# A change to a kernel

A Trainium2 kernel in raw Bass. Each change is traced through the code before it is run; then its result is given, and at the end why.

## The inputs

From the reference program:

~~~python
kernel_name = 'mk_adaln_d1_jaxref_r4_b3b721'
_drawn_inputs = setup_inputs
def setup_inputs(seed: int=0):
    np.random.seed(seed)
    _w = jnp.asarray
    def _L0_attn_setup():
        import jax, jax.numpy as jnp
        import numpy as np
        NUM_HEADS = 16
        NEG = -1000000000.0
        def _split_heads(t, h):
            *lead, s, hd = t.shape
            return jnp.swapaxes(t.reshape(*lead, s, h, hd // h), -3, -2)
        key = jax.random.key(seed)
        ks = jax.random.split(key, 5)
        B, S, D = (4, 512, 256)
        scale = 1.0 / np.sqrt(D)
        return {'x': jax.random.normal(ks[0], (B, S, D), dtype=jnp.float32), 'WQ': jax.random.normal(ks[1], (D, D), dtype=jnp.float32) * scale, 'WK': jax.random.normal(ks[2], (D, D), dtype=jnp.float32) * scale, 'WV': jax.random.normal(ks[3], (D, D), dtype=jnp.float32) * scale, 'WO': jax.random.normal(ks[4], (D, D), dtype=jnp.float32) * scale}
    _L0_attn_in = _L0_attn_setup()
    def _L0_ffn_setup():
        import jax, jax.numpy as jnp
        import numpy as np
        NUM_GEMMS = 8
        HIDDEN = 256
        INTER = 1024
        key = jax.random.key(seed)
        k_x, k_w1, k_b1, k_w2, k_b2 = jax.random.split(key, 5)
        x = jax.random.normal(k_x, (8, 512, HIDDEN), dtype=jnp.float32)
        s1 = 1.0 / np.sqrt(HIDDEN)
        s2 = 1.0 / np.sqrt(INTER)
        W1 = jax.random.uniform(k_w1, (NUM_GEMMS, INTER, HIDDEN), jnp.float32, -s1, s1)
        b1 = jax.random.uniform(k_b1, (NUM_GEMMS, INTER), jnp.float32, -s1, s1)
        W2 = jax.random.uniform(k_w2, (NUM_GEMMS, HIDDEN, INTER), jnp.float32, -s2, s2)
        b2 = jax.random.uniform(k_b2, (NUM_GEMMS, HIDDEN), jnp.float32, -s2, s2)
        return {'x': x, 'W1': W1, 'b1': b1, 'W2': W2, 'b2': b2}
    _L0_ffn_in = _L0_ffn_setup()
    _L0_c = _w((lambda *s: np.random.randn(*s).astype(np.float32) * 0.05)(16, 256))
    _L0_wmod = _w((lambda *s: np.random.randn(*s).astype(np.float32) * 0.05)(256, 6 * 256) * 256 ** (-0.5))
    _d = {'L0_attn_x': _L0_attn_in['x'], 'L0_attn_WQ': _L0_attn_in['WQ'], 'L0_attn_WK': _L0_attn_in['WK'], 'L0_attn_WV': _L0_attn_in['WV'], 'L0_attn_WO': _L0_attn_in['WO'], 'L0_ffn_W1': _L0_ffn_in['W1'], 'L0_ffn_b1': _L0_ffn_in['b1'], 'L0_ffn_W2': _L0_ffn_in['W2'], 'L0_ffn_b2': _L0_ffn_in['b2'], 'L0_c': _L0_c, 'L0_wmod': _L0_wmod}
    _x0 = _d['L0_attn_x']
    _d['L0_attn_x'] = jax.random.normal(jax.random.fold_in(jax.random.key(seed), 1), (16, 1024, 256), dtype=_x0.dtype)
    del _x0
    return _d
def setup_inputs(seed=0):
    import zlib
    import numpy as np
    out = dict(_drawn_inputs(seed))
    spreads = {}
    factors = {'L0_ffn_b1': 8.0, 'L0_ffn_b2': 8.0}
    for name, (base, spread) in spreads.items():
        noise = np.random.default_rng([zlib.crc32(name.encode()), seed]).standard_normal(out[name].shape)
        drawn = base * np.exp(spread * noise) if base else spread * noise
        out[name] = jnp.asarray(drawn.astype(out[name].dtype))
    for name, factor in factors.items():
        out[name] = (out[name] * factor).astype(out[name].dtype)
    return out
~~~

## The kernel

This version passes the check below. Parts that the changes do not touch are left out, as marked.

~~~python
from contextlib import ExitStack
import concourse.bass as bass
from concourse import mybir
F32 = mybir.dt.float32
BF16 = mybir.dt.bfloat16
ALU = mybir.AluOpType
ACT = mybir.ActivationFunctionType
AX_X = mybir.AxisListType.X
P = 128
STEPS = 48
UNIT = 12
AHEAD = 18
LAG = 2
RING = 4
WO_AT = [8, 9, 10, 11]
AT_AT = [12, 13, 14, 15]
QK_AT = [16, 17, 18, 20, 21, 22, 23, 24]
CT_AT = [25, 26, 27, 28]
FF_AT = [29, 30, 32, 33]
V_AT = [34, 35, 36, 37]
MT_AT = [7, 19, 31, 43]
def exp_step(k):
    c, j = (0, k) if k < 4 else (1, k - 4)
    diagonal = j >= 4 * c
    width = 512 - 128 * (j - 4 * c) if diagonal else 512
    return c, j, width, diagonal
def max_step(k):
    if k < 4:
# ... lines 29 to 33 left out
def adaln_block(nc, x, wq, wk, wv, wo, w1, b1, w2, b2, cT, wmod, out):
    B, S, D = x.shape
    G, O = w1.shape[0], w1.shape[1]
    NT = S // P
    DH = D // P
    KT = O // P
    EPS = 1e-5
    assert (S, D, NT, DH, KT) == (1024, 256, 8, 2, 8) and B == 2 * G
    qk_dram = nc.dram_tensor("qk_parts", [B, 2, 3, D, S], BF16, kind="Internal").ap()
    nmax_dram = nc.dram_tensor("nmax_parts", [B, 4, 3, 32, P], BF16, kind="Internal").ap()
    den_dram = nc.dram_tensor("denominators", [B, 4, 4, S], F32, kind="Internal").ap()
    rden_dram = nc.dram_tensor("reciprocals", [B, 4, 4, S], F32, kind="Internal").ap()
    gate_dram = nc.dram_tensor("gates", [B, 3 * D], F32, kind="Internal").ap()
    ff_dram = nc.dram_tensor("ff_product", [B, P, DH, D], F32, kind="Internal").ap()
    with ExitStack() as ctx:
        def sb(name, shape, dt=F32):
            return ctx.enter_context(nc.sbuf_tensor(name, shape, dt))
        def ps(name, shape):
            return ctx.enter_context(nc.psum_tensor(name, shape, F32))
        def sem(name):
            return ctx.enter_context(nc.semaphore(name))
# ... lines 55 to 57 left out
        xn = sb("xn", [P, NT, D])
        xres = sb("xres", [P, NT, D])
# ... lines 60 to 103 left out
        x_loaded, c_loaded, w12_loaded = sem("x_loaded"), sem("c_loaded"), [sem("w12_loaded0"), sem("w12_loaded1")]
# ... lines 105 to 110 left out
        a_step, a_normed, aT_ps, aT_ev = (sem(n) for n in ("a_step", "a_normed", "aT_ps", "aT_ev"))
# ... lines 112 to 116 left out
        smax_ps, smax_done, mx_joined, mT_ps, nmax_step, nmax_stored, nmax_loaded = (
            sem(n) for n in ("smax_ps", "smax_done", "mx_joined", "mT_ps", "nmax_step", "nmax_stored", "nmax_loaded"))
# ... lines 119 to 127 left out
        def stand_alone(eng):
            eng.sem_inc(waits_met, 1)
        def any_yet(count):
            return not isinstance(count, int) or count > 0
        block = ctx.enter_context(nc.Block())
        @block.sync
        def _(sp):
            def load_stack(b, g):
                for s in range(4):
                    if any_yet(32 * b + (16 if g < 2 else 32)):
                        sp.wait_ge(qk_stored[s], 32 * b + (16 if g < 2 else 32))
                        stand_alone(sp)
                if any_yet(96 * b - 96 + 24 * (g + 1)):
                    sp.wait_ge(sexp_ps, 96 * b - 96 + 24 * (g + 1))
                    stand_alone(sp)
                for r, (qp, kp) in enumerate([(0, 0), (0, 1), (0, 2), (1, 0), (1, 1), (2, 0)]):
                    for stack, m, part in ((q_stack, 0, qp), (k_stack, 1, kp)):
                        sp.dma_start(
                            stack[16 * r:16 * r + 16, g, :, :],
                            qk_dram[b, m, part, 64 * g:64 * g + 64, :].rearrange("(h d) s -> d h s", d=16),
                        ).then_inc(stack_loaded[g], 16)
            def move_maxima(b, g):
                u = 4 * b + g
                sp.wait_ge(nmax_step, 4 * u + 4)
                stand_alone(sp)
                sp.dma_start(nmax_dram[b, g].rearrange("t r q -> r t q"), nmax[:, :, :]).then_inc(nmax_stored, 16)
                sp.wait_ge(nmax_stored, 16 * u + 16)
                stand_alone(sp)
                if any_yet(24 * u - 72):
                    sp.wait_ge(sexp_ps, 24 * u - 72)
                    stand_alone(sp)
                sp.dma_start(
                    q_stack[96:99, g, :, :].rearrange("p h s -> p (h s)"),
                    nmax_dram[b, g].rearrange("t r q -> t (r q)"),
                ).then_inc(nmax_loaded, 16)
            def store_parts(b, i):
                m, oh, half = (i // 2) % 2, i // 4, i % 2
                sp.wait_ge(qk_low, 8 * b + i + 1)
                stand_alone(sp)
                sp.dma_start(
                    qk_dram[b, m, :, P * oh:P * oh + P, 512 * half:512 * half + 512].rearrange("t p s -> p t s"),
                    parts[:, i % 4, :, :],
                ).then_inc(qk_stored[i % 4], 16)
            def move_output(b, g):
                u = 4 * b + g
                sp.wait_ge(o_copied, 2 * u + 2)
                stand_alone(sp)
                sp.dma_start(den_dram[b, g], o_raw[16:P:32, g % 2, :]).then_inc(den_stored, 16)
                if any_yet(4 * b):
                    sp.wait_ge(wo_ps, 4 * b)
                    stand_alone(sp)
                for h in range(4):
                    at = 64 * (g % 2) + 16 * h
                    sp.dma_start(o_num[at:at + 16, g // 2, :], o_raw[32 * h:32 * h + 16, g % 2, :]
                                 ).then_inc(num_moved[g % 2], 16)
                sp.wait_ge(den_stored, 16 * u + 16)
                stand_alone(sp)
                sp.dma_start(den_cols[:, g % 2, :], den_dram[b, g].rearrange("h (p c) -> (h p) c", c=32)
                             ).then_inc(den_loaded, 16)
            def spread_reciprocals(b, g):
                u = 4 * b + g
                sp.wait_ge(inverted, u + 1)
                stand_alone(sp)
                sp.dma_start(rden_dram[b, g].rearrange("h (p c) -> (h p) c", c=32), den_cols[:, g % 2, :]
                             ).then_inc(rden_stored, 16)
                if any_yet(2 * b):
                    sp.wait_ge(divided, 2 * b)
                    stand_alone(sp)
                sp.wait_ge(rden_stored, 16 * u + 16)
                stand_alone(sp)
                for h in range(4):
                    at = 64 * (g % 2) + 16 * h
                    sp.dma_start(o_rden[at:at + 16, g // 2, :], rden_dram[b, g, h].partition_broadcast(16)
                                 ).then_inc(rden_spread[g % 2], 16)
            def load_x(b):
                if any_yet(4 * b):
                    sp.wait_ge(aT_ps, 4 * b)
                    stand_alone(sp)
                if any_yet(4 * b - 8):
                    sp.wait_ge(cT_ps, 4 * b - 8)
                    stand_alone(sp)
                sp.dma_start(xn[:, :, :], x[b].rearrange("(t p) d -> p t d", p=P)).then_inc(x_loaded, 16)
            def load_c(b):
                if any_yet(4 * b):
                    sp.wait_ge(gated, 4 * b)
                    stand_alone(sp)
                if any_yet(8 * b):
                    sp.wait_ge(biased, 8 * b)
                    stand_alone(sp)
                sp.dma_start(gates[:, :], gate_dram[b].partition_broadcast(P)).then_inc(c_loaded, 16)
                if any_yet(4 * b):
                    sp.wait_ge(ff_ps, 4 * b)
                    stand_alone(sp)
                sp.dma_start(ff_gated[:, :, :], ff_dram[b]).then_inc(c_loaded, 16)
                if any_yet(16 * b):
                    sp.wait_ge(out_stored, 16 * b)
                    stand_alone(sp)
                sp.dma_start(xres[:, :, :], x[b].rearrange("(t p) d -> p t d", p=P)).then_inc(c_loaded, 16)
            def store_out(b):
                sp.wait_ge(ff_done, 4 * b + 4)
                stand_alone(sp)
                sp.dma_start(out[b].rearrange("(t p) d -> p t d", p=P), xres[:, :, :]).then_inc(out_stored, 16)
            def row(b, first, last):
                for n in range(STEPS):
                    if n == 0:
                        if not last:
                            load_x(b + 1)
                        if not first:
                            load_c(b - 1)
                            load_stack(b, 3)
                    if n == 2 and not first:
                        move_output(b - 1, 3)
                    if n - 2 in MT_AT:
                        g = MT_AT.index(n - 2) + 1
                        if g < 4 or not last:
                            move_maxima(b + g // 4, g % 4)
                    if n in (14, 26, 38):
                        move_output(b, (n - 14) // 12)
                    if n % 12 == 4:
                        if n > 4:
                            spread_reciprocals(b, n // 12 - 1)
                        elif not first:
                            spread_reciprocals(b - 1, 3)
                    if n - 3 in QK_AT and not last:
                        store_parts(b + 1, QK_AT.index(n - 3))
                    if n in (24, 30, 40) and not last:
                        load_stack(b + 1, (24, 30, 40).index(n))
                    if n == 36 and not first:
                        store_out(b - 1)
            sp.dma_start(c_sb[:, :, :], cT.rearrange("(h p) b -> p h b", p=P)).then_inc(mod_loaded, 16)
            load_x(0)
            sp.dma_start(wmod_sb, wmod.rearrange("(h p) n -> p h n", p=P)).then_inc(mod_loaded, 16)
            for buf, w in ((wq_sb, wq), (wk_sb, wk), (wv_sb, wv), (wo_sb, wo)):
                sp.dma_start(buf[:, :, :], w.rearrange("(h p) n -> p h n", p=P)).then_inc(x0_weights_loaded, 16)
# ... lines 262 to 268 left out
            load_stack(0, 0)
            load_stack(0, 1)
            for i in range(4, 8):
                store_parts(0, i)
            load_stack(0, 2)
            load_stack(0, 3)
            move_maxima(0, 0)
            sp.wait_ge(mod_ps, 10)
            stand_alone(sp)
            sp.wait_ge(gate_stored, 16)
            stand_alone(sp)
            for s in range(2):
                sp.wait_ge(w12_stored[s], 64 * (G // 2))
                stand_alone(sp)
            row(0, True, False)
            with sp.Fori(1, B - 1) as b:
                row(b, False, False)
            row(B - 1, False, True)
            load_c(B - 1)
            move_output(B - 1, 3)
            spread_reciprocals(B - 1, 3)
            store_out(B - 1)
            sp.wait_ge(out_stored, 16 * B)
            stand_alone(sp)
# ... lines 293 to 299 left out
        def _(pe):
            copied, count = mod_ev, 1
            def misc_copied_by(s, value):
                nonlocal copied, count
                copied, count = s, value
            def scores_for_max(b, n, h):
# ... lines 306 to 312 left out
                nc.tensor.matmul(ps_max[:, h % 2, 0:width], q_stack[0:96, g % 4, h, P * t:P * t + P],
                                 k_stack[0:96, g % 4, h, 512 * half:512 * half + width],
                                 start=True, stop=True).then_inc(smax_ps, 1)
            def scores_for_exp(b, n, pair):
                g, k = divmod(n, UNIT)
# ... lines 318 to 344 left out
            def transpose_normed(b, i, normed, ps_sem, ev_sem):
                half, dh = divmod(i, 2)
                pe.wait_ge(normed, 4 * b + 2 * half + 2)
                pe.wait_ge(copied, count)
                misc_copied_by(ev_sem, 4 * b + i + 1)
                for t in range(4):
                    last = nc.tensor.transpose(ps_misc[:, P * t:P * t + P],
                                               xn[:, 4 * half + t, P * dh:P * dh + P], ident[:, :])
                last.then_inc(ps_sem, 1)
# ... lines 354 to 371 left out
            def project_v(b, i):
                pe.wait_ge(aT_ev, 4 * b + 4)
                pe.wait_ge(copied, count)
                misc_copied_by(v_ev, 4 * b + i + 1)
# ... lines 376 to 382 left out
            def feed_forward(b, i):
                pe.wait_ge(cT_ev, 4 * b + 4)
                pe.wait_ge(gated, 4 * b + 4)
                pe.wait_ge(copied, count)
                misc_copied_by(ff_done, 4 * b + i + 1)
                by_token(i, hT_c, ff_gated, ff_ps)
            def maxima_to_rows(b, g):
# ... lines 390 to 393 left out
                nc.tensor.matmul(ps_misc[0:32, 0:P], mx[:, g % 2, :, :].rearrange("p h t -> p (h t)"), ident[:, :],
                                 start=True, stop=True).then_inc(mT_ps, 1)
            def ff_product(i):
                g, what = divmod(i, 3)
# ... lines 398 to 403 left out
                w1t, w2t = w12[:, g % 2, 0], w12[:, g % 2, 1]
                for kt in range(KT):
                    lhs = w1t[:, kt, P * what:P * what + P] if what < 2 else b1_sb[:, g, kt:kt + 1]
                    dst = ps_exp[0:P if what < 2 else 1, i % 4, 0:D]
                    last = nc.tensor.matmul(dst, lhs, w2t[:, kt, :], start=(kt == 0), stop=(kt == KT - 1))
                last.then_inc(w12_ps, 1)
            def row(b, first, last):
                misc_copied_by(nmax_step, 16 * b + 2)
                for n in range(STEPS):
                    ahead = (n + AHEAD) // UNIT < 4 or not last
                    if ahead:
                        scores_for_max(b, n, 0)
                    scores_for_exp(b, n, 0)
                    if ahead:
                        scores_for_max(b, n, 1)
                    if n >= LAG:
                        values(b, n - LAG)
                    elif not first:
                        values(b - 1, n - LAG + STEPS)
                    if ahead:
                        scores_for_max(b, n, 2)
                    scores_for_exp(b, n, 1)
                    if ahead:
                        scores_for_max(b, n, 3)
                    if n in MT_AT:
                        g = MT_AT.index(n) + 1
                        if g < 4 or not last:
                            maxima_to_rows(b + g // 4, g % 4)
                    if not first:
                        if n in WO_AT:
                            project_out(b - 1, WO_AT.index(n))
                        if n in CT_AT:
                            transpose_normed(b - 1, CT_AT.index(n), c_normed, cT_ps, cT_ev)
                        if n in FF_AT:
                            feed_forward(b - 1, FF_AT.index(n))
                    if not last:
                        if n in AT_AT:
                            transpose_normed(b + 1, AT_AT.index(n), a_normed, aT_ps, aT_ev)
                        if n in QK_AT:
                            project_qk(b + 1, QK_AT.index(n))
                        if n in V_AT:
                            project_v(b + 1, V_AT.index(n))
            pe.wait_ge(mod_loaded, 32)
            pe.wait_ge(silu_step, 3)
# ... lines 448 to 472 left out
            for n in range(AHEAD):
                for h in range(4):
                    scores_for_max(0, n - AHEAD, h)
                ff_product(6 + n)
                if n == UNIT + 1:
                    maxima_to_rows(0, 0)
            pe.wait_ge(w12_ev, 2 * G)
            pe.wait_ge(bias_ev, G)
            pe.wait_ge(gate_step, 5)
            pe.wait_ge(ones_ready, 3)
            row(0, True, False)
            with pe.Fori(1, B - 1) as b:
                row(b, False, False)
            row(B - 1, False, True)
            for n in range(STEPS - LAG, STEPS):
                values(B - 1, n)
            for i in range(4):
                project_out(B - 1, i)
            for i in range(4):
                transpose_normed(B - 1, i, c_normed, cT_ps, cT_ev)
# ... lines 493 to 495 left out
        def _(act):
            def exp(b, n, pair):
                width = exp_step(n % UNIT)[2]
                act.wait_ge(sexp_ps, 96 * b + 2 * n + pair + 1)
                if any_yet(48 * b + n - RING + 1):
                    act.wait_ge(pv_done, 48 * b + n - RING + 1)
                nc.scalar.activation(probs[:, n % RING, 2 * pair:2 * pair + 2, 0:width],
                                     ps_exp[:, 2 * pair:2 * pair + 2, 0:width], ACT.Exp,
                                     scale=0.25).then_inc(exp_done, 1)
            def copy_output(b, n):
                g, k = divmod(n, UNIT)
                c = exp_step(k)[0]
                act.wait_ge(pv_done, 48 * b + n + 1)
                if any_yet(128 * b + 64 * (g // 2)):
                    act.wait_ge(num_moved[g % 2], 128 * b + 64 * (g // 2))
                if any_yet(16 * (4 * b + g - 1)):
                    act.wait_ge(den_stored, 16 * (4 * b + g - 1))
                nc.scalar.copy(o_raw[:, g % 2, 512 * c:512 * c + 512], ps_out[:, :]).then_inc(o_copied, 1)
            def modulate(b, i, ps_sem, ev_sem, mod, hT, mod_ready, free, free_at):
                half, dh = divmod(i, 2)
                act.wait_ge(ps_sem, 4 * b + i + 1)
                act.wait_ge(mod_ready, 3 * b + 2)
                for s, value in zip(free, free_at):
                    if any_yet(value):
                        act.wait_ge(s, value)
                nc.scalar.activation(hT[:, dh, 512 * half:512 * half + 512], ps_misc[:, :], ACT.Identity,
                                     scale=mod[:, 1, dh:dh + 1], bias=mod[:, 0, dh:dh + 1]).then_inc(ev_sem, 1)
            def modulate_a(b, i):
                modulate(b, i, aT_ps, aT_ev, mod_a, hT_a, a_step, (v_ps,), (4 * b,))
            def modulate_c(b, i):
                modulate(b, i, cT_ps, cT_ev, mod_c[:, 2:4, :], hT_c, c_step, (ff_ps,), (4 * b,))
            def high_part(b, i):
                act.wait_ge(qk_ps, 8 * b + i + 1)
                if any_yet(32 * b + 16 * (i // 4)):
                    act.wait_ge(qk_stored[i % 4], 32 * b + 16 * (i // 4))
                nc.scalar.copy(parts[:, i % 4, 0, :], ps_misc[:, :]).then_inc(qk_hi, 1)
                if any_yet(8 * b + i - 1):
                    act.wait_ge(qk_low, 8 * b + i - 1)
                nc.scalar.copy(rest[:, i % 2, :], ps_misc[:, :]).then_inc(qk_copied, 1)
            def middle_part(b, i):
                act.wait_ge(qk_rest, 8 * b + i + 1)
                nc.scalar.copy(parts[:, i % 4, 1, :], rest[:, i % 2, :]).then_inc(qk_mid, 1)
            def copy_v(b, i):
                act.wait_ge(v_ps, 4 * b + i + 1)
                if any_yet(4 * b):
                    act.wait_ge(v_copied, 4 * b)
                nc.scalar.copy(v_row[:, 2 * i:2 * i + 2, :],
                               ps_misc[:, :].rearrange("p (t d) -> p t d", t=2)).then_inc(v_ev, 1)
            def row(b, first, last):
                for n in range(STEPS):
                    exp(b, n, 0)
                    if not last:
                        if n - 1 in AT_AT:
                            modulate_a(b + 1, AT_AT.index(n - 1))
                        if n - 2 in QK_AT:
                            middle_part(b + 1, QK_AT.index(n - 2))
                        if n - 1 in QK_AT:
                            high_part(b + 1, QK_AT.index(n - 1))
                        if n - 1 in V_AT:
                            copy_v(b + 1, V_AT.index(n - 1))
                    if not first and n - 1 in CT_AT:
                        modulate_c(b - 1, CT_AT.index(n - 1))
                    exp(b, n, 1)
                    if (n - LAG) % UNIT in (3, 11):
                        if n >= LAG:
                            copy_output(b, n - LAG)
                        elif not first:
                            copy_output(b - 1, n - LAG + STEPS)
            def product_copy(i):
                g, what = divmod(i, 3)
                act.wait_ge(w12_ps, i + 1)
                if any_yet(64 * (g // 2)):
                    act.wait_ge(w12_stored[g % 2], 64 * (g // 2))
                nc.scalar.copy(ff_out[:, g % 2, what, :], ps_exp[:, i % 4, 0:D]).then_inc(w12_ev, 1)
            act.wait_ge(mod_loaded, 32)
            nc.scalar.activation(c_exp[:, :, :], c_sb[:, :, :], ACT.Exp, scale=-1.0).then_inc(cexp_done, 1)
            for i in range(4):
# ... lines 573 to 575 left out
                middle_part(0, i)
            for i in range(4):
                copy_v(0, i)
            for i in range(3 * G):
                if i % 3 < 2:
                    product_copy(i)
            act.wait_ge(w12_ps, 3 * G)
            for s in range(2):
                act.wait_ge(w12_stored[s], 64 * (G // 2))
            row(0, True, False)
            with act.Fori(1, B - 1) as b:
                row(b, False, False)
            row(B - 1, False, True)
            copy_output(B - 1, STEPS - 1)
            for i in range(4):
                modulate_c(B - 1, i)
        @block.vector
        def _(dve):
            def row_max(b, n, h):
# ... lines 595 to 614 left out
            def split_maxima(b, g, part):
                u = 4 * b + g
                m = ps_misc[0:32, 0:P]
                if part == 0:
                    dve.wait_ge(mT_ps, u + 1)
                    if any_yet(16 * u):
                        dve.wait_ge(nmax_stored, 16 * u)
                    nc.vector.tensor_scalar(nmax[:, 0, :], m, -1.0, None, ALU.mult).then_inc(nmax_step, 1)
                    dve.wait_ge(nmax_step, 4 * u + 1)
                    nc.vector.scalar_tensor_tensor(out=nrest[:, :], in0=m, scalar=-1.0, in1=nmax[:, 0, :],
                                                   op0=ALU.mult, op1=ALU.subtract).then_inc(nmax_step, 1)
                elif part == 1:
                    dve.wait_ge(nmax_step, 4 * u + 2)
                    nc.vector.tensor_copy(nmax[:, 1, :], nrest[:, :]).then_inc(nmax_step, 1)
                else:
                    dve.wait_ge(nmax_step, 4 * u + 3)
                    nc.vector.tensor_tensor(nmax[:, 2, :], nrest[:, :], nmax[:, 1, :],
                                            ALU.subtract).then_inc(nmax_step, 1)
            def norm_stats(s, src, i):
                for t in (2 * i, 2 * i + 1):
                    last = nc.vector.bn_stats(stats[:, s, t, :], src[:, t, :])
                if i == 3:
                    last.then_inc(c_step if s else a_step, 1)
            def norm_mean_var(b, s):
                step, mod = (c_step, mod_c) if s else (a_step, mod_a)
                dve.wait_ge(step, 3 * b + 1)
                if any_yet(4 * b):
                    dve.wait_ge(cT_ev if s else aT_ev, 4 * b)
                stand_alone(dve)
                for t in range(NT):
                    nc.vector.bn_aggr(mean_var[:, s, t, :], stats[:, s, t, :])
                nc.vector.tensor_copy(mod[:, :, :], mod_cols[:, b, :, :]).then_inc(step, 1)
            def norm_add_eps(b, s):
                step = c_step if s else a_step
                dve.wait_ge(step, 3 * b + 2)
                nc.vector.tensor_scalar(rstd[:, s, :], mean_var[:, s, :, 1], EPS, None, ALU.add).then_inc(step, 1)
            def norm_apply(b, s, src, i):
                dve.wait_ge(c_rstd if s else a_rstd, b + 1)
                for t in (2 * i, 2 * i + 1):
                    last = nc.vector.tensor_scalar(xn[:, t, :], src[:, t, :], mean_var[:, s, t, 0:1],
                                                   rstd[:, s, t:t + 1], ALU.subtract, ALU.mult)
                last.then_inc(c_normed if s else a_normed, 1)
            def invert(b, g):
                u = 4 * b + g
                dve.wait_ge(den_loaded, 16 * u + 16)
                nc.vector.reciprocal(den_cols[:, g % 2, :], den_cols[:, g % 2, :]).then_inc(inverted, 1)
            def divide(b, dh):
                for s in range(2):
                    dve.wait_ge(num_moved[s], 128 * b + 128)
                    dve.wait_ge(rden_spread[s], 128 * b + 128)
                nc.vector.tensor_tensor(o_num[:, dh, :], o_num[:, dh, :], o_rden[:, dh, :],
                                        ALU.mult).then_inc(divided, 1)
# ... lines 667 to 672 left out
            def attention_residual(b, i):
                dve.wait_ge(c_loaded, 48 * b + 48)
                add_to_residual(wo_ps, 4 * b + i + 1, i, x1_done)
            def feed_forward_residual(b, i):
                dve.wait_ge(biased, 8 * b + 2 * i + 2)
                add_to_residual(ff_ps, 4 * b + i + 1, i, ff_done)
            def row(b, first, last):
                for n in range(STEPS):
                    ahead = (n + AHEAD) // UNIT < 4 or not last
                    if ahead:
                        row_max(b, n, 0)
                        row_max(b, n, 1)
                    if n - 1 in MT_AT and (n - 1 != MT_AT[3] or not last):
                        g = MT_AT.index(n - 1) + 1
                        split_maxima(b + g // 4, g % 4, 0)
                    if not first:
                        if n - 1 in WO_AT:
                            attention_residual(b - 1, WO_AT.index(n - 1))
                        if n - 1 in FF_AT:
                            feed_forward_residual(b - 1, FF_AT.index(n - 1))
                    if ahead:
                        row_max(b, n, 2)
                        row_max(b, n, 3)
                    if n % UNIT == 4:
                        if n > 4:
                            invert(b, n // UNIT - 1)
                        elif not first:
                            invert(b - 1, 3)
                    if n % UNIT == 5 and (n < 36 or not last):
                        g = n // UNIT + 1
                        join_maxima(b + g // 4, g % 4)
                    for part in (1, 2):
                        if n - part in MT_AT and (n - part != MT_AT[3] or not last):
                            g = MT_AT.index(n - part) + 1
                            split_maxima(b + g // 4, g % 4, part)
                    if not last:
                        if 2 <= n < 6:
                            if n == 2:
                                dve.wait_ge(x_loaded, 16 * b + 32)
                            norm_stats(0, xn, n - 2)
                        if n == 6:
                            norm_mean_var(b + 1, 0)
                        if n == 7:
                            norm_add_eps(b + 1, 0)
                        if 9 <= n < 13:
                            norm_apply(b + 1, 0, xn, n - 9)
                    if not first:
                        if n in (6, 7):
                            divide(b - 1, n - 6)
                        if n - 1 in WO_AT:
                            i = WO_AT.index(n - 1)
                            if any_yet(4 * b - 4 + i + 1):
                                dve.wait_ge(x1_done, 4 * b - 4 + i + 1)
                            norm_stats(1, xres, i)
                        if n == 13:
                            norm_mean_var(b - 1, 1)
                        if n == 14:
                            norm_add_eps(b - 1, 1)
                        if 17 <= n < 21:
                            if not last:
                                dve.wait_ge(aT_ps, 4 * b + 8)
                            norm_apply(b - 1, 1, xres, n - 17)
            dve.wait_ge(cexp_done, 1)
            nc.vector.tensor_scalar(c_exp[:, :, :], c_exp[:, :, :], 1.0, None, ALU.add).then_inc(silu_step, 1)
            dve.wait_ge(silu_step, 1)
            nc.vector.reciprocal(c_exp[:, :, :], c_exp[:, :, :]).then_inc(silu_step, 1)
            dve.wait_ge(silu_step, 2)
            nc.vector.tensor_tensor(c_sb[:, :, :], c_sb[:, :, :], c_exp[:, :, :], ALU.mult).then_inc(silu_step, 1)
            dve.wait_ge(x_loaded, 16)
            for i in range(4):
                norm_stats(0, xn, i)
# ... lines 744 to 778 left out
                    bias_product(2 + n // 3)
                if n == UNIT - 1:
                    join_maxima(0, 0)
                if n == UNIT + 2:
                    for part in range(3):
                        split_maxima(0, 0, part)
            row(0, True, False)
            with dve.Fori(1, B - 1) as b:
                row(b, False, False)
            row(B - 1, False, True)
            invert(B - 1, 3)
            divide(B - 1, 0)
            divide(B - 1, 1)
            for i in range(4):
                attention_residual(B - 1, i)
                if any_yet(4 * (B - 1) + i + 1):
# ... lines 795 to 803 left out
        def _(pool):
            def mask(b, n):
                pool.wait_ge(exp_done, 96 * b + 2 * n + 2)
                stand_alone(pool)
                v = probs[:, n % RING, :, 0:P]
                nc.gpsimd.affine_select(out=v, in_=v, compare_op=ALU.is_ge, fill=0.0, base=0,
                                        pattern=[[0, 4], [1, P]], channel_multiplier=-1).then_inc(masked, 1)
            def copy_values(b, g):
                u = 4 * b + g
                pool.wait_ge(v_ev, 4 * b + 4)
                if any_yet(12 * (u - 1)):
                    pool.wait_ge(pv_done, 12 * (u - 1))
                stand_alone(pool)
                nc.gpsimd.tensor_copy(v_ones[:, g % 2, :, :, 0:16],
                                      v_row[:, :, 64 * g:64 * g + 64].rearrange("p t (h d) -> p t h d", h=4)
                                      ).then_inc(v_copied, 1)
            def inverse_root(b, s):
                pool.wait_ge(c_step if s else a_step, 3 * b + 3)
                nc.gpsimd.tensor_tensor(rstd[:, s, :], rstd[:, s, :], exponent[:, :],
                                        ALU.pow).then_inc(c_rstd if s else a_rstd, 1)
            def rest_of_high(b, i):
                pool.wait_ge(qk_hi, 8 * b + i + 1)
                pool.wait_ge(qk_copied, 8 * b + i + 1)
                nc.gpsimd.tensor_tensor(rest[:, i % 2, :], rest[:, i % 2, :], parts[:, i % 4, 0, :],
                                        ALU.subtract).then_inc(qk_rest, 1)
            def low_part(b, i):
                pool.wait_ge(qk_mid, 8 * b + i + 1)
                nc.gpsimd.tensor_tensor(parts[:, i % 4, 2, :], rest[:, i % 2, :], parts[:, i % 4, 1, :],
                                        ALU.subtract).then_inc(qk_low, 1)
            def gate_weights(b, i):
                w, dh = i // 2, i % 2
                pool.wait_ge(c_loaded, 48 * b + 48)
                if any_yet(4 * b):
                    pool.wait_ge(wo_ps, 4 * b)
                src, dst = ((wo_sb, wo_gated), (ff_gated, ff_gated))[w]
                nc.gpsimd.tensor_tensor(dst[:, dh, :], src[:, dh, :], gates[:, D * w:D * w + D],
                                        ALU.mult).then_inc(gated, 1)
            def gate_bias(b):
                pool.wait_ge(gated, 4 * b + 4)
                nc.gpsimd.tensor_tensor(gates[:, 2 * D:3 * D], gates[:, 2 * D:3 * D], gates[:, D:2 * D],
                                        ALU.mult).then_inc(bias_gated, 1)
            def add_bias(b, i):
                pool.wait_ge(bias_gated, b + 1)
                pool.wait_ge(c_normed, 4 * b + i + 1)
                for t in (2 * i, 2 * i + 1):
                    nc.gpsimd.tensor_tensor(xres[:, t, :], xres[:, t, :], gates[:, 2 * D:3 * D],
                                            ALU.add).then_inc(biased, 1)
            def row(b, first, last):
                for n in range(STEPS):
                    if exp_step(n % UNIT)[3]:
                        mask(b, n)
                    if n == 8 and not last:
                        inverse_root(b + 1, 0)
                    if n == 15 and not first:
                        inverse_root(b - 1, 1)
                    if not first:
                        if n in (1, 2, 3, 4):
                            gate_weights(b - 1, n - 1)
                        if n == 6:
                            gate_bias(b - 1)
                        if 20 <= n < 24:
                            add_bias(b - 1, n - 20)
                    if n % UNIT == 4 and (n < 36 or not last):
                        g = n // UNIT + 1
                        copy_values(b + g // 4, g % 4)
                    if not last:
                        if n - 1 in QK_AT:
                            rest_of_high(b + 1, QK_AT.index(n - 1))
                        if n - 2 in QK_AT:
                            low_part(b + 1, QK_AT.index(n - 2))
# ... lines 874 to 876 left out
            nc.gpsimd.memset(causal[:, :], 0.0).then_inc(const_step, 1)
            pool.wait_ge(const_step, 3)
            nc.gpsimd.affine_select(out=ident[:, :], in_=ident[:, :], compare_op=ALU.not_equal, fill=1.0, base=0,
                                    pattern=[[-1, P]], channel_multiplier=1).then_inc(consts_ready, 1)
            nc.gpsimd.affine_select(out=causal[:, 384:512], in_=causal[:, 384:512], compare_op=ALU.is_ge,
                                    fill=-1.0e30, base=0, pattern=[[-1, P]],
                                    channel_multiplier=1).then_inc(consts_ready, 1)
            pool.wait_ge(consts_ready, 2)
            nc.gpsimd.memset(k_stack[96:99, :, :, :], 1.0).then_inc(ones_ready, 1)
            pool.wait_ge(ones_ready, 1)
            for s in range(2):
                nc.gpsimd.memset(v_ones[:, s, :, :, 16:32], 1.0).then_inc(ones_ready, 1)
            def load_w12(g):
                if any_yet(3 * (g - 1)):
                    pool.wait_ge(w12_ps, 3 * (g - 1))
                for m, w in enumerate((w1, w2)):
                    pool.dma_start(w12[:, g % 2, m], w[g].rearrange("(k p) n -> p k n", p=P)
                                   ).then_inc(w12_loaded[g % 2], 16)
            def store_product(g):
                pool.wait_ge(w12_ev, 2 * g + 2)
                pool.wait_ge(bias_ev, g + 1)
                for b in (2 * g, 2 * g + 1):
                    pool.dma_start(ff_dram[b], ff_out[:, g % 2]).then_inc(w12_stored[g % 2], 16)
                    pool.dma_start(gate_dram[b:b + 1, 2 * D:3 * D], bias_row[:, g % 2, :]).then_inc(w12_stored[g % 2], 16)
            load_w12(0)
            load_w12(1)
            inverse_root(0, 0)
            for i in range(8):
                rest_of_high(0, i)
                low_part(0, i)
            copy_values(0, 0)
            for g in range(G):
                store_product(g)
                if g + 2 < G:
                    load_w12(g + 2)
            row(0, True, False)
            with pool.Fori(1, B - 1) as b:
                row(b, False, False)
            row(B - 1, False, True)
            for i in range(4):
                gate_weights(B - 1, i)
            gate_bias(B - 1)
            inverse_root(B - 1, 1)
            for i in range(4):
                add_bias(B - 1, i)
def kernel(L0_attn_x, L0_attn_WQ, L0_attn_WK, L0_attn_WV, L0_attn_WO, L0_ffn_W1, L0_ffn_b1, L0_ffn_W2, L0_ffn_b2,
# ... lines 923 to 943 left out
    for name, a in laid_out.items():
        a = np.ascontiguousarray(a)
        arrays[f"in_{name}"] = a
        args.append(nc.dram_tensor(f"in_{name}", a.shape, mybir.dt.from_np(a.dtype), kind="ExternalInput").ap())
    out = nc.dram_tensor("out_dram", laid_out["x"].shape, F32, kind="ExternalOutput").ap()
# ... lines 949 to 952 left out
~~~

## The check

Each version is built for the chip and then run in the instruction-level simulator with its race detector on. The run must end, and the outputs must be finite and agree with the reference within bounds. A version can fail by a data race, a semaphore race, a deadlock, NaN or inf, wrong values, a read of memory that it has not written, or a refusal by the build. The simulator fills memory that was never written with NaN and refuses most reads of bytes that still belong to an earlier tile. The race detector takes semaphore waits and drains, with what follows from them, as order. Queue order serves between TensorE's matmuls and transposes, except in the row-tile case below; on another engine it does not order a compute instruction's write after an earlier compute instruction's read, whatever the distance. It also counts as data races, when nothing orders them, two engines on one PSUM bank and 32-partition quadrant, reads included; two matmuls from different row tiles of one tiling mode into one bank and quadrant; and two Pool instructions in which different Q7 cores both read or both write the same 16 partitions, the cores being counted from each operand's start partition. A wait on an engine's compute instruction covers its earlier compute instructions. Most reads of SBUF or PSUM bytes last written under another tensor's name are refused, padding included.

## Change 1, to the kernel above

~~~diff
--- before.py
+++ after.py
@@ -12,13 +12,14 @@
 AHEAD = 18
 LAG = 2
 RING = 4
-WO_AT = [8, 9, 10, 11]
-AT_AT = [12, 13, 14, 15]
-QK_AT = [16, 17, 18, 20, 21, 22, 23, 24]
-CT_AT = [25, 26, 27, 28]
-FF_AT = [29, 30, 32, 33]
-V_AT = [34, 35, 36, 37]
+QK_AT = [0, 1, 2, 3, 4, 5, 12, 13]
+WO_AT = [14, 15, 16, 17]
+CT_AT = [22, 23, 24, 25]
+FF_AT = [26, 27, 28, 29]
+V_AT = [38, 39, 40, 41]
+AT_AT = [42, 44, 45, 46]
 MT_AT = [7, 19, 31, 43]
+STATS_A_AT = [30, 31, 32, 35]
 def exp_step(k):
     c, j = (0, k) if k < 4 else (1, k - 4)
     diagonal = j >= 4 * c
@@ -227,11 +228,11 @@
                 sp.wait_ge(ff_done, 4 * b + 4)
                 stand_alone(sp)
                 sp.dma_start(out[b].rearrange("(t p) d -> p t d", p=P), xres[:, :, :]).then_inc(out_stored, 16)
-            def row(b, first, last):
+            def row(b, first, last, two_more):
                 for n in range(STEPS):
+                    if n == 27 and two_more:
+                        load_x(b + 2)
                     if n == 0:
-                        if not last:
-                            load_x(b + 1)
                         if not first:
                             load_c(b - 1)
                             load_stack(b, 3)
@@ -241,18 +242,17 @@
                         g = MT_AT.index(n - 2) + 1
                         if g < 4 or not last:
                             move_maxima(b + g // 4, g % 4)
-                    if n in (14, 26, 38):
-                        move_output(b, (n - 14) // 12)
-                    if n % 12 == 4:
-                        if n > 4:
-                            spread_reciprocals(b, n // 12 - 1)
-                        elif not first:
-                            spread_reciprocals(b - 1, 3)
+                    if n in (19, 31, 43):
+                        move_output(b, n // UNIT - 1)
+                    if n in (21, 33, 45):
+                        spread_reciprocals(b, n // UNIT - 1)
+                    if n == 4 and not first:
+                        spread_reciprocals(b - 1, 3)
                     if n - 3 in QK_AT and not last:
                         store_parts(b + 1, QK_AT.index(n - 3))
-                    if n in (24, 30, 40) and not last:
-                        load_stack(b + 1, (24, 30, 40).index(n))
-                    if n == 36 and not first:
+                    if n in (18, 26, 38) and not last:
+                        load_stack(b + 1, (18, 26, 38).index(n))
+                    if n == 32 and not first:
                         store_out(b - 1)
             sp.dma_start(c_sb[:, :, :], cT.rearrange("(h p) b -> p h b", p=P)).then_inc(mod_loaded, 16)
             load_x(0)
@@ -272,6 +272,7 @@
                 store_parts(0, i)
             load_stack(0, 2)
             load_stack(0, 3)
+            load_x(1)
             move_maxima(0, 0)
             sp.wait_ge(mod_ps, 10)
             stand_alone(sp)
@@ -280,10 +281,11 @@
             for s in range(2):
                 sp.wait_ge(w12_stored[s], 64 * (G // 2))
                 stand_alone(sp)
-            row(0, True, False)
-            with sp.Fori(1, B - 1) as b:
-                row(b, False, False)
-            row(B - 1, False, True)
+            row(0, True, False, True)
+            with sp.Fori(1, B - 2) as b:
+                row(b, False, False, True)
+            row(B - 2, False, False, False)
+            row(B - 1, False, True, False)
             load_c(B - 1)
             move_output(B - 1, 3)
             spread_reciprocals(B - 1, 3)
@@ -407,8 +409,11 @@
                     dst = ps_exp[0:P if what < 2 else 1, i % 4, 0:D]
                     last = nc.tensor.matmul(dst, lhs, w2t[:, kt, :], start=(kt == 0), stop=(kt == KT - 1))
                 last.then_inc(w12_ps, 1)
-            def row(b, first, last):
-                misc_copied_by(nmax_step, 16 * b + 2)
+            def row(b, first, last, two_more):
+                if last:
+                    misc_copied_by(nmax_step, 16 * b + 2)
+                else:
+                    misc_copied_by(aT_ev, 4 * b + 8)
                 for n in range(STEPS):
                     ahead = (n + AHEAD) // UNIT < 4 or not last
                     if ahead:
@@ -436,9 +441,9 @@
                             transpose_normed(b - 1, CT_AT.index(n), c_normed, cT_ps, cT_ev)
                         if n in FF_AT:
                             feed_forward(b - 1, FF_AT.index(n))
+                    if two_more and n in AT_AT:
+                        transpose_normed(b + 2, AT_AT.index(n), a_normed, aT_ps, aT_ev)
                     if not last:
-                        if n in AT_AT:
-                            transpose_normed(b + 1, AT_AT.index(n), a_normed, aT_ps, aT_ev)
                         if n in QK_AT:
                             project_qk(b + 1, QK_AT.index(n))
                         if n in V_AT:
@@ -476,14 +481,17 @@
                 ff_product(6 + n)
                 if n == UNIT + 1:
                     maxima_to_rows(0, 0)
+                if n > UNIT + 1:
+                    transpose_normed(1, n - UNIT - 2, a_normed, aT_ps, aT_ev)
             pe.wait_ge(w12_ev, 2 * G)
             pe.wait_ge(bias_ev, G)
             pe.wait_ge(gate_step, 5)
             pe.wait_ge(ones_ready, 3)
-            row(0, True, False)
-            with pe.Fori(1, B - 1) as b:
-                row(b, False, False)
-            row(B - 1, False, True)
+            row(0, True, False, True)
+            with pe.Fori(1, B - 2) as b:
+                row(b, False, False, True)
+            row(B - 2, False, False, False)
+            row(B - 1, False, True, False)
             for n in range(STEPS - LAG, STEPS):
                 values(B - 1, n)
             for i in range(4):
@@ -541,12 +549,12 @@
                     act.wait_ge(v_copied, 4 * b)
                 nc.scalar.copy(v_row[:, 2 * i:2 * i + 2, :],
                                ps_misc[:, :].rearrange("p (t d) -> p t d", t=2)).then_inc(v_ev, 1)
-            def row(b, first, last):
+            def row(b, first, last, two_more):
                 for n in range(STEPS):
                     exp(b, n, 0)
+                    if two_more and n - 1 in AT_AT:
+                        modulate_a(b + 2, AT_AT.index(n - 1))
                     if not last:
-                        if n - 1 in AT_AT:
-                            modulate_a(b + 1, AT_AT.index(n - 1))
                         if n - 2 in QK_AT:
                             middle_part(b + 1, QK_AT.index(n - 2))
                         if n - 1 in QK_AT:
@@ -579,13 +587,16 @@
             for i in range(3 * G):
                 if i % 3 < 2:
                     product_copy(i)
+                if i >= 6 + UNIT + 2:
+                    modulate_a(1, i - 6 - UNIT - 2)
             act.wait_ge(w12_ps, 3 * G)
             for s in range(2):
                 act.wait_ge(w12_stored[s], 64 * (G // 2))
-            row(0, True, False)
-            with act.Fori(1, B - 1) as b:
-                row(b, False, False)
-            row(B - 1, False, True)
+            row(0, True, False, True)
+            with act.Fori(1, B - 2) as b:
+                row(b, False, False, True)
+            row(B - 2, False, False, False)
+            row(B - 1, False, True, False)
             copy_output(B - 1, STEPS - 1)
             for i in range(4):
                 modulate_c(B - 1, i)
@@ -676,7 +687,7 @@
             def feed_forward_residual(b, i):
                 dve.wait_ge(biased, 8 * b + 2 * i + 2)
                 add_to_residual(ff_ps, 4 * b + i + 1, i, ff_done)
-            def row(b, first, last):
+            def row(b, first, last, two_more):
                 for n in range(STEPS):
                     ahead = (n + AHEAD) // UNIT < 4 or not last
                     if ahead:
@@ -693,11 +704,10 @@
                     if ahead:
                         row_max(b, n, 2)
                         row_max(b, n, 3)
-                    if n % UNIT == 4:
-                        if n > 4:
-                            invert(b, n // UNIT - 1)
-                        elif not first:
-                            invert(b - 1, 3)
+                    if n in (21, 33, 45):
+                        invert(b, n // UNIT - 1)
+                    if n == 4 and not first:
+                        invert(b - 1, 3)
                     if n % UNIT == 5 and (n < 36 or not last):
                         g = n // UNIT + 1
                         join_maxima(b + g // 4, g % 4)
@@ -705,17 +715,16 @@
                         if n - part in MT_AT and (n - part != MT_AT[3] or not last):
                             g = MT_AT.index(n - part) + 1
                             split_maxima(b + g // 4, g % 4, part)
-                    if not last:
-                        if 2 <= n < 6:
-                            if n == 2:
-                                dve.wait_ge(x_loaded, 16 * b + 32)
-                            norm_stats(0, xn, n - 2)
-                        if n == 6:
-                            norm_mean_var(b + 1, 0)
-                        if n == 7:
-                            norm_add_eps(b + 1, 0)
-                        if 9 <= n < 13:
-                            norm_apply(b + 1, 0, xn, n - 9)
+                    if two_more:
+                        if n in STATS_A_AT:
+                            if n == STATS_A_AT[0]:
+                                dve.wait_ge(x_loaded, 16 * b + 48)
+                            norm_stats(0, xn, STATS_A_AT.index(n))
+                        if n == 36:
+                            norm_mean_var(b + 2, 0)
+                            norm_add_eps(b + 2, 0)
+                        if 39 <= n < 43:
+                            norm_apply(b + 2, 0, xn, n - 39)
                     if not first:
                         if n in (6, 7):
                             divide(b - 1, n - 6)
@@ -724,14 +733,13 @@
                             if any_yet(4 * b - 4 + i + 1):
                                 dve.wait_ge(x1_done, 4 * b - 4 + i + 1)
                             norm_stats(1, xres, i)
-                        if n == 13:
+                        if n == 19:
                             norm_mean_var(b - 1, 1)
-                        if n == 14:
                             norm_add_eps(b - 1, 1)
-                        if 17 <= n < 21:
+                        if 20 <= n < 24:
                             if not last:
                                 dve.wait_ge(aT_ps, 4 * b + 8)
-                            norm_apply(b - 1, 1, xres, n - 17)
+                            norm_apply(b - 1, 1, xres, n - 20)
             dve.wait_ge(cexp_done, 1)
             nc.vector.tensor_scalar(c_exp[:, :, :], c_exp[:, :, :], 1.0, None, ALU.add).then_inc(silu_step, 1)
             dve.wait_ge(silu_step, 1)
@@ -782,10 +790,20 @@
                 if n == UNIT + 2:
                     for part in range(3):
                         split_maxima(0, 0, part)
-            row(0, True, False)
-            with dve.Fori(1, B - 1) as b:
-                row(b, False, False)
-            row(B - 1, False, True)
+                if n == 4:
+                    dve.wait_ge(x_loaded, 32)
+                if 4 <= n < 8:
+                    norm_stats(0, xn, n - 4)
+                if n == 8:
+                    norm_mean_var(1, 0)
+                    norm_add_eps(1, 0)
+                if 9 <= n < 13:
+                    norm_apply(1, 0, xn, n - 9)
+            row(0, True, False, True)
+            with dve.Fori(1, B - 2) as b:
+                row(b, False, False, True)
+            row(B - 2, False, False, False)
+            row(B - 1, False, True, False)
             invert(B - 1, 3)
             divide(B - 1, 0)
             divide(B - 1, 1)
@@ -848,22 +866,22 @@
                 for t in (2 * i, 2 * i + 1):
                     nc.gpsimd.tensor_tensor(xres[:, t, :], xres[:, t, :], gates[:, 2 * D:3 * D],
                                             ALU.add).then_inc(biased, 1)
-            def row(b, first, last):
+            def row(b, first, last, two_more):
                 for n in range(STEPS):
                     if exp_step(n % UNIT)[3]:
                         mask(b, n)
-                    if n == 8 and not last:
-                        inverse_root(b + 1, 0)
-                    if n == 15 and not first:
-                        inverse_root(b - 1, 1)
+                    if n == 36 and two_more:
+                        inverse_root(b + 2, 0)
                     if not first:
-                        if n in (1, 2, 3, 4):
-                            gate_weights(b - 1, n - 1)
-                        if n == 6:
+                        if 8 <= n < 12:
+                            gate_weights(b - 1, n - 8)
+                        if n == 17:
                             gate_bias(b - 1)
-                        if 20 <= n < 24:
-                            add_bias(b - 1, n - 20)
-                    if n % UNIT == 4 and (n < 36 or not last):
+                        if n == 19:
+                            inverse_root(b - 1, 1)
+                        if 22 <= n < 26:
+                            add_bias(b - 1, n - 22)
+                    if n % UNIT == 6 and (n < 36 or not last):
                         g = n // UNIT + 1
                         copy_values(b + g // 4, g % 4)
                     if not last:
@@ -909,10 +927,13 @@
                 store_product(g)
                 if g + 2 < G:
                     load_w12(g + 2)
-            row(0, True, False)
-            with pool.Fori(1, B - 1) as b:
-                row(b, False, False)
-            row(B - 1, False, True)
+                if g == 2:
+                    inverse_root(1, 0)
+            row(0, True, False, True)
+            with pool.Fori(1, B - 2) as b:
+                row(b, False, False, True)
+            row(B - 2, False, False, False)
+            row(B - 1, False, True, False)
             for i in range(4):
                 gate_weights(B - 1, i)
             gate_bias(B - 1)
~~~

### Trace

1. The hunks in order.
   - Schedule lists: QK 0-5,12,13; WO 14-17; CT 22-25; FF 26-29; V 38-41; AT 42,44,45,46; MT unchanged; STATS_A 30,31,32,35.
   - SP: `load_x(b + 2)` at n=27; `move_output` at 19/31/43; `spread_reciprocals` at 21/33/45; `load_stack` at 18/26/38; `store_out` at 32; `load_x(1)` in the prologue; rows split as 0, 1..B-3, B-2, B-1.
   - PE: start-of-row `ps_misc` state; transposes for b+2; prologue transposes of sequence 1.
   - ACT: `modulate_a(b + 2)`, and four calls in the prologue.
   - DVE: `invert` moved; a-norm for b+2; c-norm at 19 and 20-23; prologue norm of 1.
   - Pool: gates at 8-11, bias at 17, roots at 19 and 36, `add_bias` 22-25, `copy_values` at 6 mod 12, and `inverse_root(1, 0)` after g=2.

2. Does the start-of-row `ps_misc` state match what the previous row leaves? In row b the last users are MT at 43, then AT at 44-46. The last call sets `misc_copied_by(ev_sem, 4 * b + i + 1)` with b+2 and i=3, giving aT_ev 4b+12. The next row declares 4(b+1)+8, the same number. Row 0 expects aT_ev 8: the prologue transposes run at n=14..17 with i=0..3 and end on 4+4=8. Row B-2 has `two_more` false, so its last user is `maxima_to_rows(B-1, 0)`, which row B-1 declares as 16b+2. No two lists share an n. All three agree.

3. Is xn safe as one buffer for both norms? Row b, n=27: `load_x(b+2)` waits aT_ps 4b+8 (b+1's transposes, made in row b-1) and cT_ps 4b (c transposes of b-1, made at n=22-25 of row b). Row 0 gives cT 0, skipped, with no c user so far. DVE then waits x_loaded 16b+48, exactly three plus b loads. The c write at n=20 waits aT_ps 4b+8; those transposes come after row b-1's c transposes on PE. In row B-2 that value is 4B, reached in row B-3. Row B-1 drops the wait, but `attention_residual` has already waited on wo_ps from PE n=14 or later there (`add_to_residual` is not printed, though it receives that count; the max waits are also unseen). PE's row B-2 transposes precede it.

4. Is hT_a overwritten early? `modulate_a(b+2)` waits v_ps 4b+8; `project_v(b+1)` reaches exactly that at n=41, after `project_qk(b+1)` on the same PE queue. In the prologue it waits v_ps 4, `project_v(0)` complete. mod_a: `norm_mean_var(b+2, 0)` waits aT_ev 4b+8, the modulations from row b-1. That wait also orders `mean_var` and `rstd` behind the previous `norm_apply`. `norm_add_eps` directly behind it waits step 3b+2, whose increment sits on the copy after all `bn_aggr`, so both RAW and the later `stats` overwrite are ordered.

5. The a chain, row b: stats end at 35 (a_step 3b+7), 36 gives 3b+8 and 3b+9, Pool at 36 waits 3b+9 and brings a_rstd to b+3, DVE at 39 waits b+3. a_normed reaches 4b+10 at n=40 and 4b+12 at n=42; PE at 42 and 45 asks for those. No cycle. `norm_apply` over the xn that `bn_stats` read is ordered through a_step and a_rstd.

6. The q/k pipeline at 0-5: can ACT and SP block each other? `high_part` i=4 at ACT n=5 waits store 0, issued by SP at n=3 after low part 0 (Pool n=2). i=5 at ACT n=6 waits store 1, which SP issues at n=4 behind `spread_reciprocals(b-1, 3)`. That needs `invert` at DVE n=4, den_loaded from SP n=2, and o_copied from ACT n=1. None needs ACT n=6. `high_part` i waits low part i-2 at Pool n=i; its mask needs only exp n=i. The gap 5 to 12 adds slack.

7. `load_stack(b+1, g)` at 18/26/38 waits sexp_ps 96b+24, +48, +72, reached at n=11, 23, 35. qk_stored asks 32(b+1)+16 or +32; stores are queued by n=16. Could a store of i+4 fill the count for i? `high_part(i+4)` waits for the full store of i first, so no. The max scores begin on b+1's groups 0, 1 and 2 at n=30, 42 and 6 of the next row, after the loads are issued.

8. Outputs. `move_output(b,0)` at 19 waits o_copied (ACT n=13) and wo_ps 4b (PE n=17). ACT at n=29 wants num_moved[0] 128b+64, queued at SP 19; n=41 wants the move at 31; next row n=5 wants the move at 43. On SP, moves and spreads alternate 19,21,31,33,43,45,2,4, so `den_cols` slots are not reused early. At n=21, 33 and 45, DVE does `invert` before split part 2, and SP does `move_maxima` before the spread; invert needs only the earlier move, so there is no loop.

9. c branch. Pool gates 8-11 precede PE 14; WO residuals 15-18 give the stats; `c_step` at 19; Pool root 19; DVE 20-23; CT needs c_normed 2 at 22 and 4 at 24. `add_bias` 22-25 waits c_normed, FF residuals 27-30 wait biased, `store_out` at 32 waits ff_done 4b. The next row's `load_c` counts hold unchanged.

10. Values. V at 38-41 is copied by ACT at 39-42; v_copied 4(b+1) is met by Pool n=30. `copy_values(b+1,0)` at 42 waits v_ev 4b+8 from ACT 42, and `values` needs it in the next row at n=2.

11. Does the prologue lock up? DVE n=9 waits a_rstd 2 from Pool, placed after `store_product(2)` and `load_w12(4)`. These need w12_ps 9 (PE n=2), w12_ev 6 and bias_ev 3; `bias_product` and its condition are partly unseen, but `2 + n // 3` gives g=2 for n 0-2. The root waits a_step 6 from DVE n=8. `load_w12(5)` now sits behind the root and feeds ff_product 15 at PE n=9; DVE n=8 needs only PE n=8. ACT runs modulations at i=20..23; PE interleaves product 20, transpose 0, product 21, transpose 1, the same order. Transpose 0 waits nmax_step 2 from DVE n=14, fed by max scores issued before it. `load_x(1)` waits aT_ps 4, long met, and stands before `move_maxima(0, 0)`.

12. Weighing. No new tensor, shape or operand kind is introduced; sequence indices reach at most B-1, as rows with `two_more` end at B-3. The riskiest new access is `load_x(b + 2)` into xn during row b; it is closed by `sp.wait_ge(cT_ps, 4 * b - 8)` and `sp.wait_ge(aT_ps, 4 * b)` evaluated at b+2. The `ps_misc` handoff across rows comes next and its counts agree. A pass is expected, with residual risk in the unprinted waits of `project_qk` and `project_out`.

Verdict before the run: it passes the check (chance of passing: 87 in 100).

### Result

The version passed the check.

## Why change 1 passed

A near version deadlocked:

~~~text
DeadlockException: Deadlock detected!
simulate(): machine quiescent with 6 timeline(s) still parked — deadlock:
  Core 0: PE waits for PL, PL waits for DVE, DVE waits for PE.
  The program has branches, so an instruction said to be still to come may never run.
  Core 0: PE is stuck at I-1722 (EventSemaphore, just before kernel.py:411): w12_loaded0 (Sem105) is 64 and must be >= 96. PL I-12521 (DMACopy, kernel.py:913) would add 16, but comes 1 instruction after I-12519, where PL is stuck; 3 more instructions would add to it.
[cut]
~~~

From that version to this one:

~~~diff
--- before.py
+++ after.py
@@ -243,11 +243,10 @@
                         if g < 4 or not last:
                             move_maxima(b + g // 4, g % 4)
-                    if n in (14, 26, 38):
-                        move_output(b, (n - 14) // 12)
-                    if n % 12 == 4:
-                        if n > 4:
-                            spread_reciprocals(b, n // 12 - 1)
-                        elif not first:
-                            spread_reciprocals(b - 1, 3)
+                    if n in (19, 31, 43):
+                        move_output(b, n // UNIT - 1)
+                    if n in (21, 33, 45):
+                        spread_reciprocals(b, n // UNIT - 1)
+                    if n == 4 and not first:
+                        spread_reciprocals(b - 1, 3)
                     if n - 3 in QK_AT and not last:
                         store_parts(b + 1, QK_AT.index(n - 3))
@@ -706,9 +705,8 @@
                         row_max(b, n, 2)
                         row_max(b, n, 3)
-                    if n % UNIT == 4:
-                        if n > 4:
-                            invert(b, n // UNIT - 1)
-                        elif not first:
-                            invert(b - 1, 3)
+                    if n in (21, 33, 45):
+                        invert(b, n // UNIT - 1)
+                    if n == 4 and not first:
+                        invert(b - 1, 3)
                     if n % UNIT == 5 and (n < 36 or not last):
                         g = n // UNIT + 1
@@ -928,8 +926,8 @@
             for g in range(G):
                 store_product(g)
+                if g + 2 < G:
+                    load_w12(g + 2)
                 if g == 2:
                     inverse_root(1, 0)
-                if g + 2 < G:
-                    load_w12(g + 2)
             row(0, True, False, True)
             with pool.Fori(1, B - 2) as b:
~~~

The likeliest break is the prologue, where sequence 1's norm is new. Pool's `inverse_root(1, 0)` waits for a_step 6, which DVE gives at its n=8 (`norm_add_eps(1, 0)`). The kept order puts `load_w12(g + 2)` ahead of that root when g is 2, so group 4's weights are requested before Pool waits on DVE.

In the near version the root came first. Group 4 feeds `ff_product(12)`, which PE meets at n=6. The message shows this: w12_loaded0 is 64 (groups 0 and 2, 32 each) and must reach 96. The missing `DMACopy` comes after I-12519, where Pool is stuck, likely the root. PE waits for Pool, Pool for DVE, and DVE for PE. DVE's own wait is not printed; it is likely the scores consumed by `row_max`, which come after PE's blocked product.

Here the next load behind the root is group 5, first used by `ff_product(15)` at PE n=9. The only product at PE n=8 is `ff_product(14)`, group 4, so DVE can reach its n=8 and free Pool. The deciding rule comes from code and message: an engine's stream stops at an unmet wait, so a load queued behind that wait cannot supply what the wait depends on. The moved `move_output`, `spread_reciprocals` and `invert` calls do not bear on this cycle.

On a chip. No chip run of this version is shown, and a pass in the simulator leaves that open.

The trace in hindsight. The forecast was right. Step 11 decided it: it set `load_w12(4)` before the root, `load_w12(5)` behind it, `ff_product(15)` at PE n=9 and DVE's need at PE n=8. It did not name the swapped order as the danger.

Two slips change nothing. Step 2, "No two lists share an n": `STATS_A_AT` and `MT_AT` both hold 31; only the seven PE lists are disjoint. Step 4, "waits step 3b+2": called with b+2, it is 3b+8, as step 5 has.

Step 3 leaned on unprinted `add_to_residual` and max waits for row B-1, step 11 on the partly printed `bias_product`. The pass settles for this checker those doubts and the unprinted waits of `project_qk` and `project_out`.

To carry over. When a wait on another engine is inserted into a queue that also issues prefetch DMAs, find the first load left behind it and the consumer's step that needs that load; it must come later than every step the wait depends on.
